# Attention block: PE slot order around the row-maximum matmul, and the split of the rotary add between VectorE and GpSimd with its waits

A Trainium2 kernel in raw Bass, reviewed for correctness before it was run.

## The reference

~~~python
import numpy as np
import jax
import jax.numpy as jnp
def _softmax(x, axis=-1):
    return jax.nn.softmax(x, axis=axis)
def _gelu(x):
    return jax.nn.gelu(x, approximate=True)
def _silu(x):
    return jax.nn.silu(x)
def _sigmoid(x):
    return jax.nn.sigmoid(x)
def _layernorm(x, axis=-1, eps=1e-05):
    m = jnp.mean(x, axis=axis, keepdims=True)
    v = jnp.var(x, axis=axis, keepdims=True)
    return (x - m) / jnp.sqrt(v + eps)
def _scatter_add(tgt, idx, src, axis=0):
    return tgt.at[idx].add(src)
def _segment_sum(src, seg, n):
    return jax.ops.segment_sum(src, seg, n)
kernel_name = 'mk_xattn_ffn_d1_seqx_r4_ba7424'
def setup_inputs(seed: int=0):
    np.random.seed(seed)
    _w = jnp.asarray
    def _rec_inputs():
        import jax
        import jax.numpy as jnp
        _rk = jax.random.key(seed)
        x = 7.22e-05 + 1 * jax.random.normal(jax.random.fold_in(_rk, 1), (1, 2048, 256), jnp.float32)
        _lenS = 2048 - jax.random.randint(jax.random.fold_in(_rk, 7), (1,), 0, max(1, 2048 // 4) + 1, jnp.int32)
        _lenS2 = 1601 - jax.random.randint(jax.random.fold_in(_rk, 8), (1,), 0, max(1, 1601 // 4) + 1, jnp.int32)
        _ctx_1024P = jax.random.normal(jax.random.fold_in(_rk, 11), (1, 16, 256), jnp.float32)
        _ctx_1024c = jax.random.dirichlet(jax.random.fold_in(_rk, 511), 0.3 * jnp.ones((16,), jnp.float32), (1, 1601))
        _ctx_1024t = jnp.einsum('bsk,bkd->bsd', _ctx_1024c, _ctx_1024P)
        _ctx_1024t = _ctx_1024t * jax.lax.rsqrt(jnp.mean(jnp.square(_ctx_1024t)) + 1e-12) * 0.953939
        ctx_1024 = 7.22013e-05 + 1.00017 * (_ctx_1024t + 0.3 * jax.random.normal(jax.random.fold_in(_rk, 611), (1, 1601, 256), jnp.float32))
        return (x, ctx_1024, _lenS2)
    x, ctx_1024, _lenS2 = _rec_inputs()
    def _L0_xattn_setup():
        import jax, jax.numpy as jnp
        import numpy as np
        D_MODEL = 256
        N_HEADS = 16
        D_Q = 64
        D_V = 64
        D_OUT = 256
        B, S = (4, 512)
        def _layer_norm(x, g, b, eps=1e-05):
            mu = jnp.mean(x, axis=-1, keepdims=True)
            var = jnp.mean((x - mu) ** 2, axis=-1, keepdims=True)
            return (x - mu) * jax.lax.rsqrt(var + eps) * g + b
        def _rope(x, theta=10000.0):
            D = x.shape[-1]
            inv_freq = 1.0 / theta ** (jnp.arange(0, D, 2, dtype=jnp.float32) / D)
            t = jnp.arange(x.shape[-2], dtype=jnp.float32)
            freqs = t[:, None] * inv_freq[None, :]
            freqs = jnp.repeat(freqs, 2, axis=-1)
            cos, sin = (jnp.cos(freqs), jnp.sin(freqs))
            x1, x2 = (x[..., 0::2], x[..., 1::2])
            rot = jnp.stack([-x2, x1], axis=-1).reshape(x.shape)
            return x * cos + rot * sin
        key = jax.random.key(seed)
        ks = jax.random.split(key, 10)
        x = jax.random.normal(ks[0], (B, S, D_MODEL), dtype=jnp.float32)
        sc = 1.0 / np.sqrt(D_MODEL)
        return {'query_sequences': x, 'key_sequences': x, 'value_sequences': x, 'key_value_sequence_lengths': jax.random.randint(ks[1], (B,), 1, S + 1), 'ln_g': jnp.ones((D_MODEL,), jnp.float32), 'ln_b': jnp.zeros((D_MODEL,), jnp.float32), 'Wq': jax.random.normal(ks[2], (D_MODEL, N_HEADS * D_Q), jnp.float32) * sc, 'bq': jnp.zeros((N_HEADS * D_Q,), jnp.float32), 'Wk': jax.random.normal(ks[3], (D_MODEL, N_HEADS * D_Q), jnp.float32) * sc, 'bk': jnp.zeros((N_HEADS * D_Q,), jnp.float32), 'Wv': jax.random.normal(ks[4], (D_MODEL, N_HEADS * D_V), jnp.float32) * sc, 'bv': jnp.zeros((N_HEADS * D_V,), jnp.float32), 'Wo': jax.random.normal(ks[5], (N_HEADS * D_V, D_OUT), jnp.float32) * (1.0 / np.sqrt(N_HEADS * D_V)), 'bo': jnp.zeros((D_OUT,), jnp.float32)}
    _L0_xattn_all = _L0_xattn_setup()
    _L0_xattn_in = {k: v for k, v in _L0_xattn_all.items() if k in ('ln_g', 'ln_b', 'Wq', 'bq', 'Wk', 'bk', 'Wv', 'bv', 'Wo', 'bo')}
    del _L0_xattn_all
    def _L0_ffn_setup():
        import jax, jax.numpy as jnp
        import numpy as np
        DIM = 256
        N_EXPERTS = 8
        D_FF = 512
        TOP_K = 2
        key = jax.random.key(seed)
        ks = jax.random.split(key, 5)
        s = 0.02
        return {'x': jax.random.normal(ks[0], (2, 512, DIM), dtype=jnp.float32), 'gate_w': jax.random.normal(ks[1], (N_EXPERTS, DIM), dtype=jnp.float32) * s, 'w1': jax.random.normal(ks[2], (N_EXPERTS, D_FF, DIM), dtype=jnp.float32) * s, 'w2': jax.random.normal(ks[3], (N_EXPERTS, DIM, D_FF), dtype=jnp.float32) * s, 'w3': jax.random.normal(ks[4], (N_EXPERTS, D_FF, DIM), dtype=jnp.float32) * s}
    _L0_ffn_all = _L0_ffn_setup()
    _L0_ffn_in = {k: v for k, v in _L0_ffn_all.items() if k in ('gate_w', 'w1', 'w2', 'w3')}
    del _L0_ffn_all
    return {'x': x, 'ctx_1024': ctx_1024, '_lenS2': _lenS2, 'L0_xattn_ln_g': _L0_xattn_in['ln_g'], 'L0_xattn_ln_b': _L0_xattn_in['ln_b'], 'L0_xattn_Wq': _L0_xattn_in['Wq'], 'L0_xattn_bq': _L0_xattn_in['bq'], 'L0_xattn_Wk': _L0_xattn_in['Wk'], 'L0_xattn_bk': _L0_xattn_in['bk'], 'L0_xattn_Wv': _L0_xattn_in['Wv'], 'L0_xattn_bv': _L0_xattn_in['bv'], 'L0_xattn_Wo': _L0_xattn_in['Wo'], 'L0_xattn_bo': _L0_xattn_in['bo'], 'L0_ffn_gate_w': _L0_ffn_in['gate_w'], 'L0_ffn_w1': _L0_ffn_in['w1'], 'L0_ffn_w2': _L0_ffn_in['w2'], 'L0_ffn_w3': _L0_ffn_in['w3']}
def reference(x, ctx_1024, _lenS2, L0_xattn_ln_g, L0_xattn_ln_b, L0_xattn_Wq, L0_xattn_bq, L0_xattn_Wk, L0_xattn_bk, L0_xattn_Wv, L0_xattn_bv, L0_xattn_Wo, L0_xattn_bo, L0_ffn_gate_w, L0_ffn_w1, L0_ffn_w2, L0_ffn_w3):
    import jax
    import jax.numpy as jnp
    def _L0_xattn_ref(query_sequences, key_sequences, value_sequences, key_value_sequence_lengths, ln_g, ln_b, Wq, bq, Wk, bk, Wv, bv, Wo, bo):
        import jax, jax.numpy as jnp
        import numpy as np
        D_MODEL = 256
        N_HEADS = 16
        D_Q = 64
        D_V = 64
        D_OUT = 256
        B, S = (4, 512)
        def _layer_norm(x, g, b, eps=1e-05):
            mu = jnp.mean(x, axis=-1, keepdims=True)
            var = jnp.mean((x - mu) ** 2, axis=-1, keepdims=True)
            return (x - mu) * jax.lax.rsqrt(var + eps) * g + b
        def _rope(x, theta=10000.0):
            D = x.shape[-1]
            inv_freq = 1.0 / theta ** (jnp.arange(0, D, 2, dtype=jnp.float32) / D)
            t = jnp.arange(x.shape[-2], dtype=jnp.float32)
            freqs = t[:, None] * inv_freq[None, :]
            freqs = jnp.repeat(freqs, 2, axis=-1)
            cos, sin = (jnp.cos(freqs), jnp.sin(freqs))
            x1, x2 = (x[..., 0::2], x[..., 1::2])
            rot = jnp.stack([-x2, x1], axis=-1).reshape(x.shape)
            return x * cos + rot * sin
        b, sq, _ = query_sequences.shape
        sk = key_sequences.shape[1]
        q_in = _layer_norm(query_sequences, ln_g, ln_b)
        k_in = _layer_norm(key_sequences, ln_g, ln_b)
        v_in = _layer_norm(value_sequences, ln_g, ln_b)
        q = (q_in @ Wq + bq).reshape(b, sq, N_HEADS, D_Q).transpose(0, 2, 1, 3)
        k = (k_in @ Wk + bk).reshape(b, sk, N_HEADS, D_Q).transpose(0, 2, 1, 3)
        v = (v_in @ Wv + bv).reshape(b, sk, N_HEADS, D_V).transpose(0, 2, 1, 3)
        q = _rope(q)
        k = _rope(k)
        scores = jnp.einsum('bhqd,bhkd->bhqk', q, k) * (1.0 / np.sqrt(D_Q))
        valid = jnp.arange(sk)[None, :] < key_value_sequence_lengths[:, None]
        scores = jnp.where(valid[:, None, None, :], scores, -jnp.inf)
        attn = jax.nn.softmax(scores, axis=-1)
        out = jnp.einsum('bhqk,bhkd->bhqd', attn, v)
        out = out.transpose(0, 2, 1, 3).reshape(b, sq, N_HEADS * D_V)
        return out @ Wo + bo
    def _L0_ffn_ref(x, gate_w, w1, w2, w3):
        import jax, jax.numpy as jnp
        import numpy as np
        DIM = 256
        N_EXPERTS = 8
        D_FF = 512
        TOP_K = 2
        orig_shape = x.shape
        xf = x.reshape(-1, orig_shape[-1])
        scores = jnp.einsum('td,ed->te', xf, gate_w)
        probs = jax.nn.softmax(scores.astype(jnp.float32), axis=-1)
        weights, idx = jax.lax.top_k(probs, TOP_K)
        weights = weights / jnp.sum(weights, axis=-1, keepdims=True)
        weights = weights.astype(x.dtype)
        x1 = jax.nn.silu(jnp.einsum('td,efd->tef', xf, w1))
        x3 = jnp.einsum('td,efd->tef', xf, w3)
        out_all = jnp.einsum('tef,edf->ted', x1 * x3, w2)
        expert_outs = jnp.take_along_axis(out_all, idx[:, :, None], axis=1)
        result = jnp.einsum('tkd,tk->td', expert_outs, weights)
        return result.reshape(orig_shape)
    x = x + _L0_xattn_ref(_layernorm(x, axis=-1), ctx_1024, ctx_1024, _lenS2, L0_xattn_ln_g, L0_xattn_ln_b, L0_xattn_Wq, L0_xattn_bq, L0_xattn_Wk, L0_xattn_bk, L0_xattn_Wv, L0_xattn_bv, L0_xattn_Wo, L0_xattn_bo)
    x = x + _L0_ffn_ref(_layernorm(x, axis=-1), L0_ffn_gate_w, L0_ffn_w1, L0_ffn_w2, L0_ffn_w3)
    return x
_drawn_inputs = setup_inputs
def setup_inputs(seed=0):
    import zlib
    import numpy as np
    out = dict(_drawn_inputs(seed))
    spreads = {'L0_xattn_ln_g': (1.0, 0.2),
     'L0_xattn_ln_b': (0.0, 0.1),
     'L0_xattn_bq': (0.0, 0.797),
     'L0_xattn_bk': (0.0, 0.8),
     'L0_xattn_bv': (0.0, 0.1),
     'L0_xattn_bo': (0.0, 0.1)}
    factors = {'L0_ffn_gate_w': 4.471, 'L0_ffn_w1': 3.906, 'L0_ffn_w2': 3.883, 'L0_ffn_w3': 3.861}
    for name, (base, spread) in spreads.items():
        noise = np.random.default_rng([zlib.crc32(name.encode()), seed]).standard_normal(out[name].shape)
        drawn = base * np.exp(spread * noise) if base else spread * noise
        out[name] = jnp.asarray(drawn.astype(out[name].dtype))
    for name, factor in factors.items():
        out[name] = (out[name] * factor).astype(out[name].dtype)
    return out
~~~

## The kernel before

This version passed the check below.

Parts that the change does not touch are left out, as marked.

~~~python
from contextlib import ExitStack
import concourse.bass as bass
from concourse import mybir
P = 128
F32 = mybir.dt.float32
BF16 = mybir.dt.bfloat16
I32 = mybir.dt.int32
U32 = mybir.dt.uint32
ALU = mybir.AluOpType
ACT = mybir.ActivationFunctionType
AX_X = mybir.AxisListType.X
S, D, H, HD = 2048, 256, 16, 64
L = 1601
E, FF = 8, 512
EPS = 1e-5
DT = D // P
KT = -(-L // P)
LP = KT * P
ST = S // P
PAIRS = H // 2
QC = 512
CH = S // QC
QT = QC // P
VW = 2 * HD + 1
BLOCKS = 2 * CH
LAG = 2
PRING = 4
QK_UNITS = 8
FT = FF // P
WC = 2 * DT * FF + FT * D
MT = (2 * S + E * (P - 1)) // P
KEY_TILES = (10, 11, 12, 13)
class Plan:
    def __init__(self, kt):
# ... lines 35 to 37 left out
        self.pool_groups = (1, self.groups // 2 + 1)
        self.dve_groups = tuple(m for m in range(self.groups) if m not in self.pool_groups)
        self.kc = kt * P // 4
        self.v_units = -(-kt // 4)
# ... lines 42 to 52 left out
        each = [self.block_parts // self.groups] * self.groups
        for j in sorted(range(self.groups), key=lambda j: order[j] not in self.pool_groups)[:self.block_parts % self.groups]:
            each[j] += 1
        self.parts_at = [list(range(sum(each[:j]), sum(each[:j + 1]))) for j in range(self.groups)]
# ... lines 57 to 67 left out
    def column_block(self, s):
        i, m = divmod(s, self.groups)
        return i + 1 if m == self.groups - 3 else None
    def row_block(self, s):
        i, m = divmod(s, self.groups)
        return i + 1 if m == self.groups - 2 else None
    def hook_slot(self, k):
        return self.groups * (1 + k // 2) + (0, 2)[k % 2]
    def v_tiles(self, v):
        return range(4 * v, min(4 * v + 4, self.kt))
    def unit_block(self, u):
        kind, c = divmod(u, 4)
        n = (QC, self.kc)[kind]
        return kind, slice(c * n, (c + 1) * n), n
def for_key_count(engine, length, program):
    count = engine.value_load(length)
# ... lines 84 to 101 left out
def build(nc, x, ctx_in, length, g, b, w_pairs, b_pairs, bv_cols, wo, bo, gate, w_exp, rope, keypos, consts, out):
    o_dram = nc.dram_tensor("attention_out", [S, H * HD], F32, kind="Internal").ap()
    x_slots = nc.dram_tensor("expert_inputs", [MT * P, 2 * D], BF16, kind="Internal").ap()
    y_slots = nc.dram_tensor("expert_outputs", [MT * P, D], F32, kind="Internal").ap()
    with ExitStack() as whole:
        def sem(name):
            return whole.enter_context(nc.semaphore(name))
        def maker(stack):
            def sb(name, shape, dt=F32):
                return stack.enter_context(nc.sbuf_tensor(name, shape, dt))
            def pb(name, shape, dt=F32):
                return stack.enter_context(nc.psum_tensor(name, shape, dt))
# ... lines 114 to 125 left out
        with ExitStack() as upto_attend:
            sb, _ = maker(upto_attend)
            XH = sb("XH", [P, DT, S], BF16)
            XL = sb("XL", [P, DT, S], BF16)
            CHI = sb("CHI", [P, DT, LP], BF16)
            CLO = sb("CLO", [P, DT, LP], BF16)
# ... lines 132 to 143 left out
def prepare(nc, sem, maker, have):
# ... lines 145 to 153 left out
    NT = KT + ST
    with ExitStack() as ctx:
        sb, pb = maker(ctx)
        Z = sb("Z", [P, NT, D])
# ... lines 158 to 163 left out
        GN = 4
        groups = [(r, t, min(t + GN, z)) for r, (a, z) in enumerate(rounds) for t in range(a, z, GN)]
        NG = len(groups)
        C_GROUPS = sum(r == 0 for r, _, _ in groups)
# ... lines 168 to 172 left out
        NB = 4
        NS = 4
# ... lines 175 to 206 left out
        C_TURNS = sum(at == 0 for *_, at in turns)
        with nc.Block() as block:
# ... lines 209 to 275 left out
            def _(dve):
# ... lines 277 to 340 left out
                dve.wait_ge(bias_ready, 1)
                dve.tensor_tensor(bob[:], bias_bank[:, 0:D], bo_b[:], ALU.add)
            @block.gpsimd
            def _(pool):
                pool.memset(zeros[:], 0.0).then_inc(zeros_made, 1)
                pool.wait_ge(keys_loaded, 16)
                pool.wait_ge(len_made, 2)
                pool.tensor_scalar(valid[:], keyb[:], len_f[:, 0:1], None, ALU.is_lt).then_inc(valid_made, 1)
                pool.tensor_scalar(invalid[:], keyb[:], len_f[:, 0:1], None, ALU.is_ge)
                pool.tensor_scalar(validc[:], cst[:, P:P + KT], len_f[:, 0:1], None, ALU.is_lt)
                pool.wait_ge(w_loaded, 32)
                pool.tensor_copy(w_hi[:], w32[:]).then_inc(w_hi_made, 1)
# ... lines 353 to 363 left out
            def _(pe):
                pe.wait_ge(small_loaded, 32)
                for n, (hi, lo, d, t, k, at) in enumerate(turns):
                    if n == C_TURNS:
                        pe.wait_ge(wo_loaded, 48)
                        J = H * HD // P
# ... lines 370 to 382 left out
def attend(nc, sem, maker, have):
# ... lines 384 to 389 left out
    with ExitStack() as ctx:
# ... lines 391 to 395 left out
        VV = [sb(f"VV_{a}", [P, KT, VW], BF16) for a in range(2)]
# ... lines 397 to 400 left out
        q32s = sb("q32s", [P, 4, QC])
        by_cos = sb("by_cos", [P, QC])
        by_sin = sb("by_sin", [P, QC])
        turned_raw = sb("turned_raw", [P, QC])
        turned = sb("turned", [P, 2, QC])
        key0 = sb("key0", [P, 1])
# ... lines 407 to 420 left out
        swapped = [sem(f"swapped{i}") for i in range(4)]
        cos_done, sin_done, raw_done, turn_done = sem("cos_done"), sem("sin_done"), sem("raw_done"), sem("turn_done")
        key0_made = sem("key0_made")
        qk_hi_made, qk_lo_made = sem("qk_hi_made"), sem("qk_lo_made")
# ... lines 425 to 447 left out
        with nc.Block() as block:
            @block.tensor
            def _(pe):
                def program(pl):
                    def project(pair, u, least=0):
# ... lines 453 to 460 left out
                        if u < QK_UNITS:
                            kind, cols, n = pl.unit_block(u)
                            hi, lo = ((XH, XL), (CHI, CLO))[kind]
                            steps = [(w, z, d) for d in range(DT) for w, z in ((w_hi, hi), (w_hi, lo), (w_lo, hi))]
                            for j, (w, z, d) in enumerate(steps):
                                ins = pe.matmul(pj[:, 0:n], w[:, kind, d, :], z[:, d, cols], start=j == 0, stop=j == len(steps) - 1)
                        else:
                            for k, t in enumerate(pl.v_tiles(u - QK_UNITS)):
# ... lines 469 to 484 left out
                    def part(p, b_, qt, h):
                        a, c = set_of(b_)
                        if c == 0 and qt == 0 and h == 0:
                            need(pe, q_loaded[a], p, 48, 48 * (1 + b_ // BLOCKS))
                            need(pe, k_loaded[a], p, 48, 48 * (1 + b_ // BLOCKS))
                        if qt == 0 and h == 0:
                            need(pe, row_made, p, BLOCKS, b_)
                        need(pe, part_read, p, BLOCKS * pl.block_parts, pl.block_parts * b_ + len(pl.parts) * qt + h + 1)
                        for bank, k0 in zip(pl.part_banks(qt, h), pl.parts[h]):
                            ins = pe.matmul(mx[:, bank, 0:pl.width], Q1[a][:, c * QC + qt * P:c * QC + (qt + 1) * P],
                                            K1[a][:, k0:k0 + pl.width], start=True, stop=True)
                        ins.then_inc(part_ready, 1)
                    def max_row(p, b_):
                        need(pe, col_made, p, BLOCKS, b_ + 1)
                        for qt in range(QT):
                            ins = pe.matmul(mx[0:1, 0, qt * P:(qt + 1) * P], max_col[:, qt:qt + 1], ident_b[:], start=True, stop=True)
                        ins.then_inc(row_ready, 1)
                    def times_v(p, s):
                        i, m = divmod(s, pl.groups)
                        a, _ = set_of(i)
                        if s in (0, pl.groups * CH):
                            need(pe, v_loaded[a], p, 16, 16)
                        if m == 0:
                            need(pe, o_copied, p, BLOCKS, i + 1)
                        if m in pl.dve_groups:
                            need(pe, lo_dve, p, BLOCKS * len(pl.dve_groups), i * len(pl.dve_groups) + pl.dve_groups.index(m) + 1)
                        else:
                            need(pe, lo_pool, p, BLOCKS * len(pl.pool_groups), i * len(pl.pool_groups) + pl.pool_groups.index(m) + 1)
                        for j, (n, t) in enumerate(pl.tiles_of(s)):
                            hi = hi_half(prob[:, s % PRING, j, :])
                            for qt in range(QT):
                                at = (qt % 2) * VW
                                pe.matmul(pv[:, qt // 2, at:at + VW], hi[:, 2 * qt * P + 1:2 * (qt + 1) * P:2], VV[a][:, t, :],
                                          start=t == 0 and qt % 2 == 0, stop=False, skip_group_check=True)
                                ins = pe.matmul(pv[:, qt // 2, at + HD:at + VW], prob_lo[:, s % PRING, j, qt * P:(qt + 1) * P],
                                                VV[a][:, t, HD:VW], start=False, stop=t == pl.kt - 1, skip_group_check=True)
                        ins.then_inc(pv_done, 1)
                    def slot_scores(p, s, last):
                        if not (last and s >= BLOCKS * pl.groups):
                            scores(p, s)
                    def slot(p, s, last):
                        behind = pl.row_block(s) is not None
                        if behind:
                            slot_scores(p, s, last)
                            if not (last and pl.row_block(s) >= BLOCKS):
                                max_row(p, pl.row_block(s))
                        for n, (b_, qt, h) in enumerate(pl.parts_of(s)):
                            if not (last and b_ >= BLOCKS):
                                part(p, b_, qt, h)
                            if n == 0 and not behind:
                                slot_scores(p, s, last)
                        if s >= LAG:
                            times_v(p, s - LAG)
                    def pair(p, last):
                        for s in range(LAG, BLOCKS * pl.groups + LAG):
                            slot(p, s, last)
                            for u in range(pl.units):
                                if not last and s == pl.hook_slot(u):
                                    project(p + 1, u, 1)
                    pe.sem_inc(pv_done, PRING)
                    for u in range(pl.units):
                        project(0, u)
                    pe.wait_ge(ones_made, 2)
                    for n in range(pl.block_parts):
                        part(0, 0, n // len(pl.parts), n % len(pl.parts))
                    max_row(0, 0)
                    for b_, qt, h in pl.parts_of(-2) + pl.parts_of(-1):
                        part(0, b_, qt, h)
                    for s in range(LAG):
                        slot(0, s, False)
                    body(pair, pe)
                for_key_count(pe, length, program)
            @block.scalar
            def _(act):
                def program(pl):
                    def load_weights(pair, least=0):
                        need(act, w_lo_made, pair, 1, 0, least)
                        act.dma_start(w32[:], w_pairs[bass.ds(pair, 1)].rearrange("a p k c n -> p (a k) c n")).then_inc(w_loaded, 16)
                        need(act, pj_read_act, pair, QK_UNITS, 0, least)
# ... lines 564 to 568 left out
                    def evacuate(pair, u, least=0):
                        kind, cols, n = pl.unit_block(u)
                        need(act, pj_ready, pair, pl.units, u + 1, least)
                        need(act, swapped[u % 4], pair, 64 * 2, 64 * (u // 4), least)
                        need(act, turn_done, pair, QK_UNITS, u - 3, least)
                        act.activation(q32[:, u % 4, 0:n], pj[:, 0:n], ACT.Identity,
                                       bias=bqk[:, kind:kind + 1]).then_inc(pj_read_act, 1)
                    def qk_hi(pair, u, least=0):
                        kind, cols, n = pl.unit_block(u)
                        need(act, turn_done, pair, QK_UNITS, u + 1, least)
                        if u in (0, 4):
                            for a in range(2):
                                need(act, (q_loaded, k_loaded)[kind][a], pair, 48, 0, least)
                        act.activation(next_hi[kind][:, cols], turned[:, u % 2, 0:n], ACT.Copy).then_inc(qk_hi_made, 1)
                    def v_hi(pair, v, least=0):
                        ts = pl.v_tiles(v)
# ... lines 585 to 604 left out
                    def copy_out(p, i):
                        need(act, pv_done, p, BLOCKS * pl.groups, pl.groups * (i + 1) + PRING)
                        need(act, o_made, p, BLOCKS, i + 1)
                        act.activation(o_raw[:, i % 2, :, :].rearrange("p (b t) v -> p b t v", b=2),
                                       pv[:, :, 0:2 * VW].rearrange("p b (t v) -> p b t v", t=2), ACT.Copy).then_inc(o_copied, 1)
                    def max_row(p, b_):
                        a, c = set_of(b_)
                        need(act, row_ready, p, BLOCKS, b_ + 1)
                        act.activation(Q2[a][HD:HD + 1, c * QC:(c + 1) * QC], mx[0:1, 0, :], ACT.Copy, scale=-1.0).then_inc(row_made, 1)
                    def slot(p, s, last):
                        i, m = divmod(s, pl.groups)
                        if pl.row_block(s) is not None and not (last and pl.row_block(s) >= BLOCKS):
                            max_row(p, pl.row_block(s))
                        if not (last and s >= BLOCKS * pl.groups):
                            exps(p, s)
                        if m == 1 and s > pl.groups:
                            copy_out(p, i - 1)
                    def pair(p, last):
                        for s in range(LAG, BLOCKS * pl.groups + LAG):
                            slot(p, s, last)
                            if not last:
                                if s == LAG:
                                    load_weights(p + 1, 1)
                                if s == pl.groups - 1:
                                    split_weights(p + 1, 1)
                                for k in range(pl.units + 2):
                                    if s == pl.hook_slot(k):
                                        hooks(p + 1, k, 1)
                    act.sem_inc(exp_done, 2)
                    act.sem_inc(o_copied, 1)
                    for k in range(pl.units + 1):
                        if k < QK_UNITS:
                            evacuate(0, k)
                        if 0 <= k - QK_UNITS < pl.v_units:
                            v_hi(0, k - QK_UNITS)
                        if 0 <= k - 3 < QK_UNITS:
                            qk_hi(0, k - 3)
                    max_row(0, 0)
                    for s in range(LAG):
                        slot(0, s, False)
                    body(pair, act)
                for_key_count(act, length, program)
            @block.vector
            def _(dve):
                def program(pl):
                    def cosines(pair, u, least=0):
                        kind, cols, n = pl.unit_block(u)
                        need(dve, pj_read_act, pair, QK_UNITS, u + 1, least)
                        need(dve, turn_done, pair, QK_UNITS, u, least)
                        dve.tensor_tensor(by_cos[:, 0:n], q32[:, u % 4, 0:n], (ropeq, ropek)[kind][:, 0, cols], ALU.mult).then_inc(cos_done, 1)
                    def turn(pair, u, least=0):
                        kind, cols, n = pl.unit_block(u)
                        need(dve, cos_done, pair, QK_UNITS, u + 1, least)
                        need(dve, sin_done, pair, QK_UNITS, u + 1, least)
                        need(dve, qk_lo_made, pair, QK_UNITS, u - 1, least)
                        if kind == 0:
                            dve.tensor_tensor(turned[:, u % 2, 0:n], by_cos[:, 0:n], by_sin[:, 0:n], ALU.add).then_inc(turn_done, 1)
                            return
                        dve.tensor_tensor(turned_raw[:, 0:n], by_cos[:, 0:n], by_sin[:, 0:n], ALU.add).then_inc(raw_done, 1)
                        need(dve, raw_done, pair, 4, u - 4 + 1, least)
                        if u == 4:
                            dve.tensor_copy(key0[:], turned_raw[:, 0:1]).then_inc(key0_made, 1)
                            need(dve, key0_made, pair, 1, 1, least)
                        dve.scalar_tensor_tensor(out=turned[:, u % 2, 0:n], in0=invalid[:, cols], scalar=key0[:, 0:1],
                                                 in1=turned_raw[:, 0:n], op0=ALU.mult, op1=ALU.add).then_inc(turn_done, 1)
                    def v_lo(pair, v, least=0):
                        ts = pl.v_tiles(v)
                        need(dve, v_hi_made, pair, pl.v_units, v + 1, least)
                        for a in range(2):
                            ins = dve.tensor_tensor(next_v[:, a, ts[0]:ts[-1] + 1, 0:HD],
                                                    pj[:, 0:len(ts) * P].rearrange("p (t c) -> p t c", c=P)[:, :, a * HD:(a + 1) * HD],
                                                    next_v[:, a, ts[0]:ts[-1] + 1, HD:2 * HD], ALU.subtract)
                        ins.then_inc(v_lo_made, 1)
                    def hooks(pair, k, least=0):
                        if 0 <= k - 1 < QK_UNITS:
                            cosines(pair, k - 1, least)
                    def part(p, b_, qt, h):
                        need(dve, part_ready, p, BLOCKS * pl.block_parts, pl.block_parts * b_ + len(pl.parts) * qt + h + 1)
                        dve.tensor_reduce(part_max[:, b_ % 2, qt, h:h + 1], mx[:, pl.part_banks(qt, h)[0]:pl.part_banks(qt, h)[-1] + 1, 0:pl.width],
                                          mybir.AxisListType.XY, ALU.max).then_inc(part_read, 1)
                    def max_column(p, b_):
                        need(dve, part_read, p, BLOCKS * pl.block_parts, pl.block_parts * (b_ + 1) + pl.part_slots)
                        need(dve, row_ready, p, BLOCKS, b_)
                        dve.tensor_reduce(max_col[:], part_max[:, b_ % 2, :, 0:len(pl.parts)], AX_X, ALU.max).then_inc(col_made, 1)
                    def low(p, s):
                        g = pl.gsize[s % pl.groups]
                        need(dve, exp_done, p, BLOCKS * pl.kt, pl.tiles_of(s)[-1][0] + 1 + 2)
                        dve.tensor_tensor(prob_lo[:, s % PRING, 0:g, :], prob[:, s % PRING, 0:g, :],
                                          hi_half(prob[:, s % PRING, 0:g, :])[:, :, 1::2], ALU.subtract).then_inc(lo_dve, 1)
                    def inverse(p, i):
                        need(dve, o_copied, p, BLOCKS, i + 1 + 1)
                        dve.reciprocal(rden[:, i % 2, :], o_raw[:, i % 2, :, 2 * HD]).then_inc(rden_made, 1)
                    def slot(p, s, last):
                        i, m = divmod(s, pl.groups)
                        for b_, qt, h in pl.parts_of(s):
                            if not (last and b_ >= BLOCKS):
                                part(p, b_, qt, h)
                        if pl.column_block(s) is not None and not (last and pl.column_block(s) >= BLOCKS):
                            max_column(p, pl.column_block(s))
                        if m in pl.dve_groups and not (last and s >= BLOCKS * pl.groups):
                            low(p, s)
                        if m == 1 and s > pl.groups:
                            inverse(p, i - 1)
                    def pair(p, last):
                        for s in range(LAG, BLOCKS * pl.groups + LAG):
                            slot(p, s, last)
                            if not last:
                                for k in range(pl.units + 2):
                                    if s == pl.hook_slot(k):
                                        hooks(p + 1, k, 1)
                                    if s == pl.hook_slot(k) + 1 and 0 <= k - 1 < QK_UNITS:
                                        turn(p + 1, k - 1, 1)
                                    if s == pl.hook_slot(k) + 1 and 0 <= k - QK_UNITS < pl.v_units:
                                        v_lo(p + 1, k - QK_UNITS, 1)
                    dve.sem_inc(part_read, pl.part_slots)
                    for a in range(2):
                        dve.memset(K2[a][HD:HD + 1, :], 1.0).then_inc(ones_made, 1)
                        dve.tensor_copy(next_v[:, a, :, 2 * HD], validc[:])
                    for k in range(pl.units + 2):
                        if 0 <= k - 2 < QK_UNITS:
                            turn(0, k - 2)
                        if 0 <= k - 1 < QK_UNITS:
                            cosines(0, k - 1)
                        if 0 <= k - QK_UNITS < pl.v_units:
                            v_lo(0, k - QK_UNITS)
                    for n in range(pl.block_parts):
                        part(0, 0, n // len(pl.parts), n % len(pl.parts))
                    max_column(0, 0)
                    for b_, qt, h in pl.parts_of(-2) + pl.parts_of(-1):
                        part(0, b_, qt, h)
                    for s in range(LAG):
                        slot(0, s, False)
                    body(pair, dve)
                for_key_count(dve, length, program)
            @block.gpsimd
            def _(pool):
                def program(pl):
                    def split_weights(pair, least=0):
                        need(pool, w_hi_made, pair, 1, 1, least)
                        pool.tensor_tensor(w_lo[:], w32[:], w_hi[:], ALU.subtract).then_inc(w_lo_made, 1)
                    def sines(pair, u, least=0):
                        kind, cols, n = pl.unit_block(u)
                        need(pool, swapped[u % 4], pair, 64 * 2, 64 * (u // 4 + 1), least)
                        need(pool, turn_done, pair, QK_UNITS, u, least)
                        pool.tensor_tensor(by_sin[:, 0:n], q32s[:, u % 4, 0:n], (ropeq, ropek)[kind][:, 1, cols], ALU.mult).then_inc(sin_done, 1)
                    def qk_lo(pair, u, least=0):
                        kind, cols, n = pl.unit_block(u)
                        need(pool, qk_hi_made, pair, QK_UNITS, u + 1, least)
                        pool.tensor_tensor(next_lo[kind][:, cols], turned[:, u % 2, 0:n], next_hi[kind][:, cols],
                                          ALU.subtract).then_inc(qk_lo_made, 1)
                    def low(p, s):
                        g = pl.gsize[s % pl.groups]
                        need(pool, exp_done, p, BLOCKS * pl.kt, pl.tiles_of(s)[-1][0] + 1 + 2)
                        pool.tensor_tensor(prob_lo[:, s % PRING, 0:g, :], prob[:, s % PRING, 0:g, :],
                                           hi_half(prob[:, s % PRING, 0:g, :])[:, :, 1::2], ALU.subtract).then_inc(lo_pool, 1)
                    def hooks(pair, k, least=0):
                        if 0 <= k - 2 < QK_UNITS:
                            qk_lo(pair, k - 2, least)
                        if 0 <= k - 1 < QK_UNITS:
                            sines(pair, k - 1, least)
                    def output(p, i):
                        need(pool, rden_made, p, BLOCKS, i + 1)
                        pool.tensor_tensor(o_sum[:], o_raw[:, i % 2, :, 0:HD], o_raw[:, i % 2, :, HD:2 * HD], ALU.add).then_inc(o_summed, 1)
                        need(pool, o_summed, p, BLOCKS, i + 1)
                        need(pool, o_stored[i % 2], p, 16 * BLOCKS // 2, 16 * (i // 2 + 1))
                        pool.tensor_tensor(o_out[:, i % 2, :, :], o_sum[:], rden[:, i % 2, :].unsqueeze(2).to_broadcast([P, QT, HD]),
                                           ALU.mult).then_inc(o_made, 1)
                    def slot(p, s, last):
                        i, m = divmod(s, pl.groups)
                        if m in pl.pool_groups and not (last and s >= BLOCKS * pl.groups):
                            low(p, s)
                        if m == 1 and s > pl.groups:
                            output(p, i - 1)
                    def pair(p, last):
                        for s in range(LAG, BLOCKS * pl.groups + LAG):
                            slot(p, s, last)
                            if not last:
                                if s == pl.groups - 1:
                                    split_weights(p + 1, 1)
# ... lines 784 to 797 left out
            def _(sp):
                def program(pl):
                    def swap(pair, u, least=0):
                        kind, cols, n = pl.unit_block(u)
                        need(sp, pj_read_act, pair, QK_UNITS, u + 1, least)
                        for h in range(2):
# ... lines 804 to 827 left out
                    def pair(p, last):
                        for s in range(LAG, BLOCKS * pl.groups + LAG):
                            if s % pl.groups == 1 and s > pl.groups:
                                store(p, s // pl.groups - 1)
                            if last:
# ... lines 833 to 840 left out
                            if s == pl.hook_slot(12) + 1:
                                load_v(p + 1, 0)
                        if not last:
                            load_q(p + 1, 1)
                            load_k(p + 1, 1)
# ... lines 846 to 873 left out
def project_out(nc, sem, maker, have):
# ... lines 875 to 877 left out
    HALF = WC // 2
    wo_hi, wo_lo, bob = (have[k] for k in ("wo_hi", "wo_lo", "bob"))
    J = H * HD // P
    with ExitStack() as ctx:
        sb, pb = maker(ctx)
        o_in = sb("o_in", [P, 2, J * P])
        OH = sb("OH", [P, 2, J, P], BF16)
        OL = sb("OL", [P, 2, J, P], BF16)
# ... lines 886 to 892 left out
        YF = sb("YF", [P, 2, DT, P])
# ... lines 894 to 909 left out
        STEPS = ST + 5
        with nc.Block() as block:
# ... lines 912 to 951 left out
            def _(pool):
                pool.wait_ge(in_loaded, 32)
                for step in range(STEPS):
                    t = step
                    if t < ST:
                        pool.tensor_tensor(x1[:, t, :], x1[:, t, :], bob[:], ALU.add).then_inc(bias_added, 1)
                    n = step
                    if n < 2 * E:
# ... lines 960 to 966 left out
            def _(dve):
                for step in range(STEPS):
# ... lines 969 to 974 left out
                    if 0 <= t < ST:
                        dve.wait_ge(bias_added, t + 1)
                        dve.wait_ge(wp_ready, t + 1)
                        dve.tensor_tensor(x1[:, t, :], wp[t % 2][:, 0:D], x1[:, t, :], ALU.add).then_inc(x1_made, 1)
                        dve.wait_ge(x1_made, t + 1)
                        dve.bn_stats(stats[:, t % 2, :], x1[:, t, :]).then_inc(st_made, 1)
# ... lines 981 to 1032 left out
def mixture(nc, sem, maker, have):
# ... lines 1034 to 1041 left out
    TURN = 6
    TURNS = (MT - 2) // TURN
    with ExitStack() as ctx:
# ... lines 1045 to 1110 left out
        with nc.Block() as block:
            @block.sync
            def _(sp):
                def load(i, q=0):
                    if not isinstance(q, int) or i >= 2:
                        need(sp, xt_ready, q, TURN, i - 1)
                    sp.sem_inc(load_turn, 1)
# ... lines 1118 to 1122 left out
                def turn(q, tiles_, last):
                    for j in tiles_:
                        if not last or j + 2 < tiles_.stop:
                            load(j + 2, q)
                        store(j - 1, q)
# ... lines 1128 to 1166 left out
            def _(pool):
                def gather(into, k, t, done):
                    pool.indirect_dma_start(into[:, t, :], None, y_slots,
                                            bass.IndirectOffsetOnAxis(slot[:, k, t:t + 1], 0)).then_inc(done, 16)
                def wait_stores(k):
# ... lines 1172 to 1179 left out
                for k in range(2):
                    for t in range(ST):
                        pool.indirect_dma_start(x_slots, bass.IndirectOffsetOnAxis(slot[:, k, t:t + 1], 0),
                                                yrows[:, t, :], None).then_inc((scattered_low, scattered_high)[k], 16)
                pool.wait_ge(scattered_high, 16 * ST)
                pool.sem_inc(rows_placed, 1)
# ... lines 1186 to 1194 left out
            def _(dve):
# ... lines 1196 to 1200 left out
                def choose():
                    ranks = rank8.unsqueeze(1).to_broadcast([P, ST, E])
                    left = logits
                    for k in range(2):
# ... lines 1205 to 1211 left out
                        if k == 0:
                            then(dve.scalar_tensor_tensor(out=g8[2][:], in0=pick[0][:], scalar=-3e38, in1=logits[:],
                                                          op0=ALU.mult, op1=ALU.add))
                            left = g8[2]
                    dve.tensor_tensor(chosen[:], pick[0][:], pick[1][:], ALU.add).then_inc(chosen_made, 1)
                    dve.tensor_tensor(top[:, 2, :], top[:, 1, :], top[:, 0, :], ALU.subtract).then_inc(routed, 1)
                def place():
                    dve.wait_ge(counted, 1)
                    then(dve.tensor_copy(count[:], py[0][:, 0:E]))
                    then(dve.tensor_tensor(filled[:], count[:].unsqueeze(2).to_broadcast([P, E, ST]),
                                           multiples.unsqueeze(1).to_broadcast([P, E, ST]), ALU.is_gt))
                    then(dve.tensor_reduce(tiles[:, 0, :], filled[:], AX_X, ALU.add))
                    then(dve.tensor_tensor(tri[:], tiles[:, 0, :].unsqueeze(1).to_broadcast([P, E, E]),
                                           experts_before.rearrange("p (a b) -> p a b", b=E), ALU.mult))
                    then(dve.tensor_reduce(tiles[:, 1, :], tri[:], AX_X, ALU.add))
                    then(dve.tensor_scalar(tiles[:, 3, :], tiles[:, 1, :], float(P), None, ALU.mult))
                    then(dve.tensor_tensor(slot_of[:], pc[:, 0:ST * E].rearrange("p (t e) -> p t e", e=E),
                                           tiles[:, 3, :].unsqueeze(1).to_broadcast([P, ST, E]), ALU.add))
                    for k in range(2):
                        then(dve.tensor_tensor(g8[k][:], slot_of[:], pick[k][:], ALU.mult))
                        then(dve.tensor_reduce(slot_f[:, k, :], g8[k][:], AX_X, ALU.add))
                    then(dve.tensor_tensor(slot_f[:, 2, :], slot_f[:, 0, :], slot_f[:, 1, :], ALU.min))
                    then(dve.tensor_tensor(slot_f[:, 3, :], slot_f[:, 0, :], slot_f[:, 1, :], ALU.max))
                    dve.tensor_copy(slot[:], slot_f[:, 2:4, :]).then_inc(slots_made, 1)
                    then(dve.tensor_tensor(tiles[:, 2, :], tiles[:, 1, :], tiles[:, 0, :], ALU.add))
                    then(dve.tensor_tensor(ended[:], tile_numbers[0:1, :].unsqueeze(2).to_broadcast([1, MT, E]),
                                           tiles[0:1, 2, :].unsqueeze(1).to_broadcast([1, MT, E]), ALU.is_ge))
# ... lines 1239 to 1299 left out
                for k, y in enumerate((y_low, y_high)):
                    for t in range(ST):
# ... lines 1302 to 1305 left out
                        dve.scalar_tensor_tensor(out=x1[:, t, :], in0=y[:, t, :], scalar=ew_by[:, k, t:t + 1],
                                                 in1=x1[:, t, :], op0=ALU.mult, op1=ALU.add).then_inc(weighted, 1)
            @block.tensor
            def _(pe):
# ... lines 1310 to 1380 left out
_INS = ["x", "ctx_1024", "_lenS2", "L0_xattn_ln_g", "L0_xattn_ln_b", "w_pairs", "b_pairs", "bv_cols", "L0_xattn_Wo",
        "L0_xattn_bo", "gate", "w_exp", "rope", "keypos", "consts"]
def kernel(**inputs):
# ... lines 1384 to 1402 left out
    a["rope"] = np.stack([np.tile(np.cos(angle), (4, 1)),
                          np.tile(np.concatenate([-np.sin(angle), np.sin(angle)]), (2, 1))]).astype(np.float32)
# ... lines 1405 to 1407 left out
    a["consts"] = np.concatenate([np.eye(P, dtype=np.float32), key.reshape(KT, P).T,
                                  np.tile(np.arange(E, 0, -1, dtype=np.float32), (P, 1)),
                                  np.triu(np.ones((P, P), np.float32), 1),
                                  np.tile(np.tril(np.ones((E, E), np.float32), -1).reshape(-1), (P, 1)),
                                  np.tile(P * np.arange(ST, dtype=np.float32), (P, 1)),
                                  np.tile(np.arange(MT, dtype=np.float32), (P, 1))], axis=1)
    nc = bacc.Bacc("TRN2", target_bir_lowering=False, num_devices=1)
    arrays, args = {}, []
    for name in _INS:
        v = np.ascontiguousarray(a[name])
        arrays[f"in_{name}"] = v
        args.append(nc.dram_tensor(f"in_{name}", v.shape, mybir.dt.from_np(v.dtype), kind="ExternalInput").ap())
    out = nc.dram_tensor("out", [1, S, D], F32, kind="ExternalOutput").ap()
# ... lines 1421 to 1424 left out
~~~

## The change

The change shortens two critical chains in the attention stage. On the tensor engine, a slot that turns the column of maxima into a row now does so ahead of the slot's score matmuls, so ScalarE gets the row sooner. For key units, the add of the cosine and sine products moves from VectorE to GpSimd, directly behind the sine product. VectorE then only picks up `turned_raw` and applies the invalid-key replacement, and the waits in `turn` are reduced to match.

~~~diff
--- before.py
+++ after.py
@@ -522,13 +522,13 @@
                     def slot_scores(p, s, last):
                         if not (last and s >= BLOCKS * pl.groups):
                             scores(p, s)
                     def slot(p, s, last):
+                        if pl.row_block(s) is not None and not (last and pl.row_block(s) >= BLOCKS):
+                            max_row(p, pl.row_block(s))
                         behind = pl.row_block(s) is not None
                         if behind:
                             slot_scores(p, s, last)
-                            if not (last and pl.row_block(s) >= BLOCKS):
-                                max_row(p, pl.row_block(s))
                         for n, (b_, qt, h) in enumerate(pl.parts_of(s)):
                             if not (last and b_ >= BLOCKS):
                                 part(p, b_, qt, h)
                             if n == 0 and not behind:
@@ -653,15 +653,13 @@
                         need(dve, turn_done, pair, QK_UNITS, u, least)
                         dve.tensor_tensor(by_cos[:, 0:n], q32[:, u % 4, 0:n], (ropeq, ropek)[kind][:, 0, cols], ALU.mult).then_inc(cos_done, 1)
                     def turn(pair, u, least=0):
                         kind, cols, n = pl.unit_block(u)
-                        need(dve, cos_done, pair, QK_UNITS, u + 1, least)
-                        need(dve, sin_done, pair, QK_UNITS, u + 1, least)
                         need(dve, qk_lo_made, pair, QK_UNITS, u - 1, least)
                         if kind == 0:
+                            need(dve, sin_done, pair, QK_UNITS, u + 1, least)
                             dve.tensor_tensor(turned[:, u % 2, 0:n], by_cos[:, 0:n], by_sin[:, 0:n], ALU.add).then_inc(turn_done, 1)
                             return
-                        dve.tensor_tensor(turned_raw[:, 0:n], by_cos[:, 0:n], by_sin[:, 0:n], ALU.add).then_inc(raw_done, 1)
                         need(dve, raw_done, pair, 4, u - 4 + 1, least)
                         if u == 4:
                             dve.tensor_copy(key0[:], turned_raw[:, 0:1]).then_inc(key0_made, 1)
                             need(dve, key0_made, pair, 1, 1, least)
@@ -746,8 +744,12 @@
                         kind, cols, n = pl.unit_block(u)
                         need(pool, swapped[u % 4], pair, 64 * 2, 64 * (u // 4 + 1), least)
                         need(pool, turn_done, pair, QK_UNITS, u, least)
                         pool.tensor_tensor(by_sin[:, 0:n], q32s[:, u % 4, 0:n], (ropeq, ropek)[kind][:, 1, cols], ALU.mult).then_inc(sin_done, 1)
+                        if kind == 1:
+                            need(pool, cos_done, pair, QK_UNITS, u + 1, least)
+                            need(pool, sin_done, pair, QK_UNITS, u + 1, least)
+                            pool.tensor_tensor(turned_raw[:, 0:n], by_cos[:, 0:n], by_sin[:, 0:n], ALU.add).then_inc(raw_done, 1)
                     def qk_lo(pair, u, least=0):
                         kind, cols, n = pl.unit_block(u)
                         need(pool, qk_hi_made, pair, QK_UNITS, u + 1, least)
                         pool.tensor_tensor(next_lo[kind][:, cols], turned[:, u % 2, 0:n], next_hi[kind][:, cols],
~~~

## The check

The check is the build for the chip, then a run in the instruction-level simulator with its race detector on. The run must end, and the outputs must be finite and agree with the reference within bounds. The ways it can end:

A. it passes
B. a data race: two accesses to the same memory (SBUF, PSUM or DRAM) that nothing orders, a PSUM bank conflict among them
C. a semaphore race: a wait that different increments can meet, or an increment or clear that is not ordered with a wait and can change what the wait sees
D. deadlock or hang: instructions wait on each other for ever, whether the build finds the cycle, the simulator stops, or the run times out
E. NaN or inf turns up in an output or on the way
F. wrong values: finite, but they differ from the reference by more than the check allows
G. a read of memory that was never written or still holds another tile's data, or an access out of bounds
H. the build refuses the kernel: no space, an operand or instruction that the hardware rules do not allow, or a check of the builder such as low-precision accumulation
I. the chip stops the program with an error

## The review, before the run

**PE order.** `max_row` now precedes `slot_scores` in row-block slots.
- It waits for `col_made >= b_+1`. VectorE supplies that in the slot before (`column_block` at `groups - 3`, `row_block` at `groups - 2`).
- `max_column` needs only parts from slots up to `groups - 3`, plus the earlier `row_ready`. None of this needs the scores of the present slot, so no cycle forms.
- ScalarE already runs `max_row` before `exps(p, s)`, so the two engines now agree.
- `mx` bank 0: `max_column` waits for every `part_read` of the block, so VectorE's reads are over before the row matmul writes.
- The next parts still follow `max_row` on PE. The first part of a block waits on `row_made`, which covers ScalarE's read of the row. Safe.

**Key units (u = 4..7), `turned_raw`.**
- GpSimd waits `cos_done >= u+1` and its own `sin_done >= u+1`, adds, and increments `raw_done`. VectorE waits `raw_done >= u-3`. That is four increments per pair against a stride of 4, so the counts match.
- Reuse of `turned_raw`: `sines(u)` waits `turn_done >= u`, so the previous `key0` copy and `scalar_tensor_tensor` have finished.
- Reuse of `by_cos`: `cosines(u)` waits `turn_done >= u`. `turn(u-1)` waited for `raw_done`, so GpSimd's read is over.
- Reuse of `by_sin`: the same `turn_done` wait in `sines` covers it.

**Deadlock through the new `cos_done` wait.**
- In the prologue VectorE runs `turn(u-1)` and then `cosines(u)`. GpSimd already had to wait for `turn_done >= u`, so the added wait needs only the next VectorE instruction.
- In the loop both sit at the same hook slot. GpSimd's `low` and `output` precede `hooks`, and VectorE's slot work needs nothing that GpSimd issues later.
- GpSimd's prologue is not shown, but the new wait adds no edge back to GpSimd.

**Query units (u = 0..3), `by_cos`.** This place deserves the least trust.
- The old `turn` began with `need(dve, cos_done, pair, QK_UNITS, u + 1, least)` for both kinds. The new kind-0 path waits only for `qk_lo_made` and `sin_done`, then reads `by_cos[:, 0:n]`.
- The writer is `cosines` on VectorE itself. The Trainium skill's VectorE page says the drain between two VectorE instructions does not make a read after a write safe without a semaphore.
- An indirect path would have to run through `sin_done`. `sines(u)` waits for `swapped` (DMA of `q32`) and `turn_done >= u`, which is the previous unit's turn. Neither follows `cosines(u)`. `qk_lo_made >= u-1` also concerns older units.
- Prologue, u = 0: `cosines(0)` is issued at k = 1, and at k = 2 `turn(0)` waits for `sin_done >= 1`. No VectorE instruction and no wait on a VectorE increment lies between them. The same holds for u = 1, 2, 3.
- In the loop one slot lies between them; its waits do not name `cos_done`, though some may cover `cosines(u)` by an indirect path.
- A second reuse is that of `q32`. `evacuate(u+4)` overwrites `q32[:, u % 4]` after `turn_done >= u+1`.
- Elsewhere the code waits for same-engine results: `key0_made`, `x1_made`, `o_summed`, `part_read`, and `then(...)` in `place`. The new GpSimd code waits for its own `sin_done`. That pattern suggests the detector demands such waits.

**Other points.**
- Shapes and dtypes of the moved add are unchanged, all fp32 in SBUF, so GpSimd may run it. It is the same sum, so numerics hold.
- No buffer is newly allocated or left unwritten. Each touched semaphore keeps a single incrementing engine.
- In-order simulation would probably still give right values, so the remaining doubt is whether same-engine accesses are checked.

Chances: A 19%, B 73%, C 2%, D 3%, E 0.5%, F 1%, G 0.5%, H 0.5%, I 0.5%.

Forecast: B

## The result

The version failed with a data race.

~~~text
RaceCondition: Single-core race (core 0)
READ(by_cos) without proper synchronization with prior op WRITE(by_cos) which is DVE instruction #161, but this READ is only synchronized with DVE instructions through #156.
Prior Instruction I-18314 : DVE TensorTensor wait:S[pj_read_act]>=1 out=[dt.float32@by_cos_set:[[512, 128], [1, 512]]] in=[dt.float32@q32_set:[[2048, 128], [1, 512]], dt.float32@ropeq_set:[[4096, 128], [1, 512]]] op=AluOpType.mult  update:S[cos_done]++1
Current Instruction I-18316 : DVE TensorTensor wait:S[sin_done]>=1 out=[dt.float32@turned_set:[[1024, 128], [1, 512]]] in=[dt.float32@by_cos_set:[[512, 128], [1, 512]], dt.float32@by_sin_set:[[512, 128], [1, 512]]] op=AluOpType.add  update:S[turn_done]++1
~~~

## The repair

A later version passed the same check. Against the failing version:

~~~diff
--- before.py
+++ after.py
@@ -648,18 +648,19 @@
             def _(dve):
                 def program(pl):
                     def cosines(pair, u, least=0):
                         kind, cols, n = pl.unit_block(u)
                         need(dve, pj_read_act, pair, QK_UNITS, u + 1, least)
                         need(dve, turn_done, pair, QK_UNITS, u, least)
                         dve.tensor_tensor(by_cos[:, 0:n], q32[:, u % 4, 0:n], (ropeq, ropek)[kind][:, 0, cols], ALU.mult).then_inc(cos_done, 1)
                     def turn(pair, u, least=0):
                         kind, cols, n = pl.unit_block(u)
+                        need(dve, cos_done, pair, QK_UNITS, u + 1, least)
                         need(dve, qk_lo_made, pair, QK_UNITS, u - 1, least)
                         if kind == 0:
                             need(dve, sin_done, pair, QK_UNITS, u + 1, least)
                             dve.tensor_tensor(turned[:, u % 2, 0:n], by_cos[:, 0:n], by_sin[:, 0:n], ALU.add).then_inc(turn_done, 1)
                             return
                         need(dve, raw_done, pair, 4, u - 4 + 1, least)
                         if u == 4:
                             dve.tensor_copy(key0[:], turned_raw[:, 0:1]).then_inc(key0_made, 1)
                             need(dve, key0_made, pair, 1, 1, least)
~~~

## Why

**The fault.** The failing version drops two waits from the head of `turn`: `need(dve, cos_done, pair, QK_UNITS, u + 1, least)` and the matching `sin_done` wait. For query units (`kind == 0`) only `sin_done` comes back. The add that follows still reads `by_cos[:, 0:n]`, but nothing it waits for says that the `by_cos` write has completed.

The writer is `cosines`, also on VectorE. It increments `cos_done`, on which the kind-0 path no longer waits.

**How the message comes about.**
- The prior instruction waits `S[pj_read_act]>=1` and updates `cos_done`. That is `cosines` with u + 1 = 1, so u = 0.
- The current instruction waits `S[sin_done]>=1`, writes `turned_set` and updates `turn_done`. That is the kind-0 add of `turn`, also with u = 0.
- In VectorE's prologue loop, k = 1 issues `cosines(0)`. At k = 2 the call `turn(0)` comes first, ahead of `cosines(1)`. So no other `by_cos` access stands between them.
- `turn(0)` has the wait for `qk_lo_made` with value u - 1 = -1, which can order nothing, and `sin_done` at 1.
- `sin_done` is incremented by GpSimd's `sines(0)`. That waits for `swapped[0]` and for `turn_done` at 0. The swap on the sync engine waits for `pj_read_act`, a ScalarE increment. The chain starts beside `cosines(0)`, not behind it.

So the detector sees the read synchronised with VectorE only "through #156", while the write is "#161". Being earlier in the same queue does not count as order. VectorE instructions #157 to #160 are the two `memset` and two `tensor_copy` instructions of the prologue, issued before `cosines(0)`.

In the prologue the same gap holds for u = 1, 2, 3. `sines(u)` waits for `turn_done >= u`, which belongs to the previous unit and precedes `cosines(u)`. Only one report is printed, so these are read from the code only.

**The repair.** It adds one line at the head of `turn`, for both kinds: `need(dve, cos_done, pair, QK_UNITS, u + 1, least)`. For kind 0 this makes the add wait for the completion of the very instruction that wrote `by_cos`. That is a real order, not just a silenced check. It cannot stall for ever on itself, because `cosines(u)` precedes `turn(u)` in VectorE's order, both in the prologue and in the loop.

For kind 1 the line looks redundant for `by_cos`. GpSimd now does that add after `need(pool, cos_done, pair, QK_UNITS, u + 1, least)`, and VectorE then waits for `raw_done`. A repair with the wait inside `if kind == 0:` alone was not run, so whether the check would accept it is open.

**What has nothing to do with it.** The passing version keeps the earlier `max_row` on the tensor engine, the move of the `turned_raw` add to GpSimd, and the `sin_done` wait inside the kind-0 branch. None of these caused the failure.

**A second place.** `evacuate(u + 4)` overwrites `q32[:, u % 4]` after `turn_done` reaches u + 1. In the failing version that increment no longer stood behind a wait for `cosines(u)`, which reads the same buffer, but it comes from `turn(u)`, which VectorE issues after `cosines(u)`. No message reports a race on `q32`.

## On a chip

The Trainium skill's VectorE page reports that consecutive VectorE instructions with no semaphore between them can read stale data, so the missing wait is a real hazard and not only a matter for the checker. In this kernel the `sin_done` wait, behind a DMA and a GpSimd product, may delay the read long enough, but no line guarantees that; on a chip it was not run.

## The review in hindsight

The review named the cause and the letter. The deciding step was to compare the waits of the kind-0 path with what it reads: "The new kind-0 path waits only for `qk_lo_made` and `sin_done`, then reads `by_cos[:, 0:n]`."

It then looked for an indirect route and closed it: "Neither follows `cosines(u)`." It also named the first place, "Prologue, u = 0", which is the pair of instructions in the message.

Its one open doubt was "whether same-engine accesses are checked". It answered this from the code's own habit of waiting on `key0_made`, `x1_made` and the new `sin_done` wait on GpSimd, and the run agreed. The clearance of the tensor-engine order held up: it stays in the version that passed. The kind-1 path stays there too, but with the added `cos_done` wait in `turn`, so its clearance without that wait was not tested by a passing run.

## What to carry to other kernels

When a wait is removed because work has moved to another engine, list for every branch what it still reads, and find a semaphore increment by each writer, or by a later compute instruction of its engine, among that branch's remaining waits or behind them, or an explicit drain. Being later in the same engine's queue is not such a wait: the detector refused a VectorE read right behind a VectorE write. A wait on a sibling product does not by itself cover the other buffer.
